# A change to a kernel

A Trainium2 kernel in raw Bass for eight cores. Each change is traced through the code before it is run; then its result is given, and at the end why.

## The inputs

From the reference program:

~~~python
kernel_name = 'mk_seq_postln_d1_jaxref_1024_1b75bf'
~~~

The reference program's inputs, by name, type and shape, before any split over the cores:

~~~text
L0_attn_x: float32 [8, 2048, 1024]
L0_attn_wq_w: float32 [1024, 1024]
L0_attn_wq_b: float32 [1024]
L0_attn_wk_w: float32 [1024, 1024]
L0_attn_wk_b: float32 [1024]
L0_attn_wv_w: float32 [1024, 1024]
L0_attn_wv_b: float32 [1024]
L0_attn_wo_w: float32 [1024, 1024]
L0_attn_wo_b: float32 [1024]
L0_ffn_wqkv: float32 [2, 1024, 1536]
L0_ffn_q_scale: float32 [2, 64]
L0_ffn_k_scale: float32 [2, 64]
L0_ffn_wo: float32 [2, 512, 1024]
L0_ffn_ln_g: float32 [2, 1024]
L0_ffn_ln_b: float32 [2, 1024]
L0_ffn_w1: float32 [2, 1024, 5460]
L0_ffn_b1: float32 [2, 5460]
L0_ffn_w2: float32 [2, 2730, 1024]
L0_ffn_b2: float32 [2, 1024]
~~~

## The kernel

This version passes the check below. Parts that the changes do not touch are left out, as marked.

~~~python
import contextlib
import collections
import itertools
import numpy as np
import ml_dtypes
import concourse.bass as bass
import concourse.mybir as mybir
from concourse.bass_utils import run_bass_kernel_spmd
F32 = mybir.dt.float32
BF16 = mybir.dt.bfloat16
AF = mybir.ActivationFunctionType
ALU = mybir.AluOpType
AX = mybir.AxisListType
BF = ml_dtypes.bfloat16
D = 1024
T = 2048
NT = T // 128
NF = D // 128
NP = 8
HD = 64
GSCALE = HD ** -0.5
LP = 4
WIN = 512
NW = T // WIN
HID = 2730
HIDP = 2816
NHC = HIDP // 128
QK_SCALE = 8.0
GOFF = 60.0
LOFF = 36.0
MASKED = -30000.0
SHUF_SWAP = [i ^ 1 for i in range(32)]
def _pair_perm():
    pp = np.empty(HD, np.int64)
    pp[0::2] = np.arange(32)
    pp[1::2] = np.arange(32) + 32
    return pp
def host_constants():
# ... lines 39 to 48 left out
    c["g_cos"] = np.tile(cos64, (2, 1)).astype(np.float32)
    c["g_sin"] = np.tile(sin64, (2, 1)).astype(np.float32)
# ... lines 51 to 57 left out
    def inter(even, odd):
        out = np.empty((64, T))
        out[0::2] = even; out[1::2] = odd
        return np.tile(out, (2, 1)).astype(np.float32)
# ... lines 62 to 75 left out
def prep_weights(inp):
# ... lines 77 to 79 left out
    def rows(a, k):
        m = a.shape[1]
        return np.ascontiguousarray(a.reshape(k, 128, m).transpose(1, 0, 2).reshape(128, k * m))
    def spread(v):
        return np.ascontiguousarray(np.broadcast_to(np.asarray(v).reshape(1, -1), (128, np.asarray(v).size)))
# ... lines 85 to 98 left out
    for l in range(2):
# ... lines 100 to 103 left out
        qs = np.tile(np.asarray(inp["L0_ffn_q_scale"][l])[perm], 2)
        ks = np.tile(np.asarray(inp["L0_ffn_k_scale"][l])[perm], 2)
# ... lines 106 to 123 left out
    def __init__(self):
        self.tr = self.qk = self.nk = self.mlp = self.w2 = None
        self.av, self.segs, self.done, self.ex = [], [], [], []
MM = {"V": 8, "K": 8, "Q": 8, "s": 1, "W": 8, "X": 8, "v": 8, "k": 8, "q": 8, "o": 4, "h": 8, "Y": 8}
PAIR_JOBS = [("K", 0), ("K", 1), ("s", 4), ("K", 2), ("s", 5), ("K", 3), ("s", 6), ("Q", 0), ("s", 7), ("Q", 1), ("s", 0),
             ("Q", 2), ("s", 1), ("Q", 3), ("s", 2), ("s", 3)]
LAYER_TILES = [[(4, 0, 0, 512)], [(5, 128, 0, 384), (7, 384, 384, 128)], [(6, 256, 0, 256), (1, 0, 256, 256)],
               [(3, 0, 0, 512)], [(2, 0, 0, 384), (0, 0, 384, 128)]]
def layer_units(w):
    if w > 0:
        return LAYER_TILES
    return [LAYER_TILES[0], LAYER_TILES[1], LAYER_TILES[2][:1]]
# ... lines 136 to 149 left out
    def bank(self, job):
        if self.wide:
            self.turn = (self.turn + 1) % 4
            return 4 + self.turn
        return 13 - max(6, self.banks[-1]) if self.banks else 6
    def now(self):
        return len(self.steps)
    def push(self, kind, l, a, b, ready=0):
        self.queue.append((ready, (kind, l, a, b)))
        self.queue.sort(key=lambda j: "ho".find(j[1][0]) % 3)
    def step(self, mm=0, qk=None, tr=None, mlp=None, w2=None, nk=None):
        s = Step()
        now = self.now()
# ... lines 163 to 202 left out
    def mm_left(self):
        return sum(2 if j[0] == "h" else MM[j[0]] for _, j in self.queue) + (self.open[2] - self.open[1] if self.open else 0)
    def follow(self, job, now):
        kind, l, a, b = job
# ... lines 207 to 216 left out
        elif kind in "kq":
# ... lines 218 to 220 left out
    def closed(self, n, now):
        kind, l, a, b = self.chunks[n]
        if kind == "g" and a == NP - 1:
            for t in range(4 * b, 4 * b + 4):
                for h in range(2):
                    self.push("W", 0, t, h, now + (8 if b < 3 else 4))
        elif kind == "l" and b == LP - 1 and a < NW - 1:
            for i in range(4):
                for h in range(2):
                    self.push("o", l, 4 * a + i, h, now + 3 + 4 * i)
# ... lines 231 to 276 left out
    def window_jobs(self, l, w):
        for c in range(LP):
            self.push("k", l, w, c)
            self.push("q", l, w, c)
            if c > 0 and c < 3:
                self.push("v", l, w, 2 * c - 2)
                self.push("v", l, w, 2 * c - 1)
    def norm(self, mm):
        if self.norms and self.norms[0][0] <= self.now():
            _, l, w, c = self.norms.pop(0)
            u = len(self.units)
            self.units.append((None, (l, w, c), False, False))
            self.later[self.now() + 1].append(("F", l, (w, c)))
            self.ended[("n", l, w, c)] = self.now()
            self.step(mm, nk=u)
# ... lines 292 to 348 left out
    def unit_ready(self, l, w, c):
        need = ("n", l, w, c)
        if self.wide and self.open is not None or ("v", l, w, 3) not in self.ended:
            return False
        return need in self.ended and self.ended[need] + 2 < self.now()
class Sems:
    def __init__(self, nc, es):
        self.nc, self.es = nc, es
    def add(self, *names):
        for n in names:
            self.__setattr__(n, self.es.enter_context(self.nc.semaphore(n)))
# ... lines 360 to 362 left out
    def __init__(self):
        self.n = 0
    def up(self):
        self.n += 1
        return 1
def build_nc():
    nc = bass.Bass("TRN2", target_bir_lowering=False)
    X = nc.dram_tensor("x", [T, D], F32, kind="ExternalInput").ap()
    OUT = nc.dram_tensor("out", [T, D], F32, kind="ExternalOutput").ap()
    dins = {}
    def din(name, shape, dt=F32):
        dins[name] = nc.dram_tensor(name, list(shape), dt, kind="ExternalInput").ap()
# ... lines 375 to 387 left out
    spill_x2 = nc.dram_tensor("spill_x2", [T, D], F32, kind="Internal").ap()
    spill_x3 = nc.dram_tensor("spill_x3", [T, D], F32, kind="Internal").ap()
    spill_x1 = [nc.dram_tensor(f"spill_x1{l}", [T + 1, D], F32, kind="Internal").ap() for l in range(2)]
    plan = Plan()
    JOBS, INDEX, UNITS, CHUNKS, STEPS = plan.jobs, plan.index, plan.units, plan.chunks, plan.steps
    before, last, evicted, nv, ns = [], {}, [], 0, 0
# ... lines 394 to 402 left out
    lchunk = {c[1:]: n for n, c in enumerate(CHUNKS) if c[0] == "l"}
    NU = len(UNITS)
# ... lines 405 to 413 left out
    NM = len(mlp_order[0])
    def mlp_pair(i):
        if i < 9:
            return i % 3, i - 3 if i >= 3 else None
        p = (i - 9) % 4
        if i - 9 >= 4:
            return p, i - 4
        return p, 6 + p if p < 3 else None
# ... lines 422 to 424 left out
    with es:
        KB = 1024
        base = 3
        arena = es.enter_context(nc.sbuf_tensor("ARENA", [128, (207 - base) * KB // 4], F32)).ap()
        s = Sems(nc, es)
        m = Mem()
        def at(kb, elems, dt, p0=0, pn=128):
            size = 4 if dt == F32 else 2
            e0 = int((kb - base) * KB) // size
            return arena.bitcast(dt)[p0:p0 + pn, e0:e0 + elems]
        def small(name, cols, dt=F32):
            return es.enter_context(nc.sbuf_tensor(name, [128, cols], dt)).ap()
# ... lines 437 to 453 left out
        PS = es.enter_context(nc.psum_tensor("PS", [128, 4096], F32)).ap()
        PSB = PS.bitcast(BF16)
        def bank(b, n=1):
            return PS[:, b * 512:(b + n) * 512]
        def bank16(b):
            return PSB[:, b * 1024:(b + 1) * 1024]
# ... lines 460 to 462 left out
        m.OT = [at(83 + 4 * c, T, BF16) for c in range(NP)]
# ... lines 464 to 479 left out
        m.RA = [at(187 + 4 * i, 512, F32) for i in range(2)]
        m.RB = [at(189 + 4 * i, 512, F32) for i in range(2)]
        m.R = [at(195 + 2 * i, 512, F32) for i in range(2)]
# ... lines 483 to 490 left out
        m.oT = [[at(101 + 4 * w + c, 512, BF16) for c in range(LP)] for w in range(2)]
        m.TR = [at(k, 512, F32) for k in (109, 111, 113, 123)]
        m.qT = [[at(115 + 4 * w + c, 512, BF16) for c in range(LP)] for w in range(2)]
        m.LB = at(125, D, F32)
        m.TAB = [at(k, 4 * 512, F32) for k in (59, 131, 139, 131)]
        m.SQL = [at(k, 512, BF16) for k in (179, 180, 129, 130)]
        m.HB = [at(163 + 2 * i, D, BF16) for i in range(2)]
        m.LG = at(167, D, F32)
        m.RI = at(199, D, F32)
        m.SR = [at(203 + i / 2, 128, F32) for i in range(2)]
        m.W1 = [at(35 + 4 * i, NF * 256, BF16) for i in range(4)]
        m.H2 = [[at(51 + 22 * b + c, 512, BF16) for c in range(NHC)] for b in range(NW)]
        m.W2 = at(139, NHC * D, BF16)
        m.XM = [at(183 + 4 * i, D, F32) for i in range(3)]
        m.B2 = at(195, D, F32)
        m.GL = [at(199 + 2 * i, 512, F32) for i in range(3)]
        m.XB2 = [at(199 + 2 * i, D, BF16) for i in range(2)]
        m.X2R = [at(35 + 4 * i, D, F32) for i in range(4)]
        s.add("D_c", "D_cs", "D_bv", "D_x0", "D_x1", "D_x2", "D_x3", "D_qk0", "D_qk1", "D_wv0", "D_wv1", "D_wo", "D_bo",
              "D_z", "D_lw", "D_lo", "D_lc", "D_sc", "D_tab0", "D_tab1", "D_tab2", "D_xr0", "D_xr1", "D_xr2", "D_xr3",
              "D_st0", "D_st1", "D_st2", "D_st3", "D_sh0", "D_sh1", "D_sh2", "D_sh3", "D_b2", "D_w10", "D_w11", "D_w12", "D_w13",
              "D_w2", "D_mx0", "D_mx1", "D_mx2", "D_ms0", "D_ms1", "D_ms2", "D_y0", "D_y1", "D_y2", "D_y3",
              "T_tr", "T_pj", "T_qk", "T_av", "T_a", "T_g", "T_w2",
              "S_xt", "S_exp", "S_pj", "S_sq", "S_ri", "S_rc", "S_rs", "S_gg", "S_own", "S_gel", "S_xb",
              "V_cst", "V_xc", "V_pj", "V_ra", "V_rb", "V_ta", "V_kq", "V_oe", "V_rs", "V_rc", "V_own", "V_g", "V_mv", "V_ln",
              "V_x0", "V_lb", "V_h2", "V_w2",
              "P_one", "P_kq", "P_sq", "P_ot", "P_xr", "P_xb", "P_tab", "P_ab", "P_own", "P_lone")
        D_x = [s.D_x0, s.D_x1, s.D_x2, s.D_x3]
        D_qk = [s.D_qk0, s.D_qk1]
        D_wv = [s.D_wv0, s.D_wv1]
        D_tab = [s.D_tab0, s.D_tab1, s.D_tab2, s.D_tab1]
        D_xr = [s.D_xr0, s.D_xr1, s.D_xr2, s.D_xr3]
        D_st = [s.D_st0, s.D_st1, s.D_st2, s.D_st3]
        D_sh = [s.D_sh0, s.D_sh1, s.D_sh2, s.D_sh3]
        D_w1 = [s.D_w10, s.D_w11, s.D_w12, s.D_w13]
        D_mx = [s.D_mx0, s.D_mx1, s.D_mx2]
        D_ms = [s.D_ms0, s.D_ms1, s.D_ms2]
        D_y = [s.D_y0, s.D_y1, s.D_y2, s.D_y3]
        P4 = [at(111, D, BF16), at(199, D, BF16), at(205, D, BF16)]
        def exps(u):
            kind, l, a, b = CHUNKS[UNITS[u][0]]
            if valued[u] % 4 < 3:
                return m.P[valued[u] % 4]
            return P4[2 if kind == "l" else int(a >= 4)]
        def job_done(e, *job):
            e.wait_ge(s.T_pj, INDEX[job] + 1)
        def job_evicted(e, g):
            eng, n = evicted[g]
            if eng == "V":
                e.wait_ge(s.V_pj, n)
            else:
                e.wait_ge(s.S_pj, n)
        rope = {j: r for r, j in enumerate(j for j in JOBS if j[0] in "KQ")}
        rope_job = {r: j for j, r in rope.items()}
        def rope_index(p, idx):
            return rope[("Q", 0, p, idx) if idx < 4 else ("K", 0, p, idx - 4)]
        def lrope(l, w, r):
            return 32 * l + 8 * w + r
        def tab_ready(e, l, w):
            e.wait_ge(D_tab[w], 16 * ((2 * l + 1 + (w == 3)) if w % 2 else l + 1))
        def ln_index(stage, t):
            return 16 * stage + t
        def after_w2(e, l):
            e.wait_ge(s.T_w2, 16 * (l + 1))
        def sync_program(e):
            for i in range(2):
                e.dma_start(out=m.XIN[i], in_=X[i * 128:(i + 1) * 128, :]).then_inc(D_x[i], 16)
            e.dma_start(out=ident, in_=dins["ident"]).then_inc(s.D_c, 16)
            e.dma_start(out=tri, in_=dins["tri"]).then_inc(s.D_c, 16)
            e.dma_start(out=ones2, in_=dins["ones2"]).then_inc(s.D_c, 16)
            e.dma_start(out=bqk, in_=dins["bqk"]).then_inc(s.D_c, 16)
            for i in range(2, 4):
                e.dma_start(out=m.XIN[i], in_=X[i * 128:(i + 1) * 128, :]).then_inc(D_x[i], 16)
            e.dma_start(out=m.BV, in_=dins["bv"]).then_inc(s.D_bv, 16)
            for l in range(2):
                e.dma_start(out=sc[l], in_=dins[f"l{l}_sc"]).then_inc(s.D_sc, 16)
                e.dma_start(out=m.SR[l], in_=dins[f"l{l}_sr"]).then_inc(s.D_sc, 16)
            e.dma_start(out=m.COS, in_=dins["g_cos"]).then_inc(s.D_cs, 16)
            e.dma_start(out=m.SIN, in_=dins["g_sin"]).then_inc(s.D_cs, 16)
            for i in range(4, NT):
                e.wait_ge(s.V_xc, i - 3)
                e.dma_start(out=m.XIN[i % 4], in_=X[i * 128:(i + 1) * 128, :]).then_inc(D_x[i % 4], 16)
            for l in range(2):
# ... lines 574 to 576 left out
            job_done(e, "Q", 0, NP - 1, 3)
            e.dma_start(out=m.BO, in_=dins["bo"]).then_inc(s.D_bo, 16)
            e.wait_ge(s.V_rb, 64)
            for t in range(4):
                e.dma_start(out=m.XR[t], in_=X[t * 128:(t + 1) * 128, :]).then_inc(D_xr[t], 16)
            for t in range(NT):
                e.wait_ge(s.V_ln, ln_index(0, t) + 1)
                e.dma_start(out=spill_x2[t * 128:(t + 1) * 128, :], in_=m.XR[t % 4]).then_inc(D_st[t % 4], 16)
                if t + 4 < NT:
# ... lines 586 to 594 left out
        def sync_layer(e, l):
# ... lines 596 to 602 left out
            if l == 0:
                e.wait_ge(s.V_pj, evicted[INDEX[("W", 0, 15, 1)]][1])
            else:
                e.wait_ge(s.V_h2, NM)
# ... lines 607 to 617 left out
            for w in range(NW):
                if w == 1:
                    e.wait_ge(s.P_ab, lrope(l, 1, 7) + 1)
                    e.dma_start(out=m.TAB[3], in_=dins["xpos"][3]).then_inc(D_tab[3], 16)
                for t in range(4 * w, 4 * w + 4):
                    e.wait_ge(s.V_pj, evicted[INDEX[("o", l, t, 1)]][1])
                    e.dma_start(out=spill_x1[l][t * 128 + 1:(t + 1) * 128 + 1, :], in_=m.XR[t % 4]).then_inc(D_st[t % 4], 16)
                    e.wait_ge(D_st[t % 4], 16 * (k0 + t // 4 + 1))
                    if t == 0:
                        e.wait_ge(s.D_z, 32)
                    e.dma_start(out=m.XR[t % 4][:, 512:1024], in_=spill_x1[l][t * 128:(t + 1) * 128, 512:1024]).then_inc(D_sh[t % 4], 16)
                    if 1 <= t and t + 3 < NT:
                        e.wait_ge(s.V_ln, ln_index(l + 1, t - 1) + 1)
                        if l == 1:
                            e.wait_ge(D_ms[(t + 3) % 3], 16 * ((t + 3) // 3 + 1))
                        e.dma_start(out=m.XR[(t - 1) % 4], in_=src[(t + 3) * 128:(t + 4) * 128, :]).then_inc(D_xr[(t - 1) % 4], 16)
            e.wait_ge(s.P_ot, 48 + 16 * l)
            e.dma_start(out=m.B2, in_=dins[f"l{l}_b2"]).then_inc(s.D_b2, 16)
            for t in range(3):
                e.dma_start(out=m.XM[t], in_=spill_x1[l][t * 128 + 1:(t + 1) * 128 + 1, :]).then_inc(D_mx[t], 16)
            if l == 1:
                e.wait_ge(s.T_g, 2 * NM)
                for t in range(4):
                    e.dma_start(out=m.X2R[t], in_=spill_x2[t * 128:(t + 1) * 128, :]).then_inc(D_y[t], 16)
            for t in range(NT):
                nst = 6 if t % 3 == 0 else 5
                if l == 0:
                    e.wait_ge(s.V_w2, t + 1)
                    if t == 5:
                        e.dma_start(out=m.TAB[0], in_=dins["xpos"][0]).then_inc(s.D_tab0, 16)
                    e.dma_start(out=spill_x3[t * 128:(t + 1) * 128, :], in_=m.XM[t % 3]).then_inc(D_ms[t % 3], 16)
                else:
                    e.wait_ge(s.V_ln, ln_index(3, t) + 1)
                    e.dma_start(out=OUT[t * 128:(t + 1) * 128, :], in_=m.XM[t % 3]).then_inc(D_ms[t % 3], 16)
                if t + 3 < NT:
# ... lines 653 to 659 left out
        def gpsimd_program(e):
            own, sq, xr, xb = Count(), Count(), Count(), Count()
            e.dma_start(out=m.WV[0], in_=dins["wv"][0]).then_inc(s.D_wv0, 16)
            e.dma_start(out=m.WQK[0], in_=dins["wqk"][0]).then_inc(s.D_qk0, 16)
            e.memset(m.Vall[:, :, 64:128], 1.0).then_inc(s.P_one, 1)
            e.dma_start(out=m.WV[1], in_=dins["wv"][1]).then_inc(s.D_wv1, 16)
            e.dma_start(out=m.WQK[1], in_=dins["wqk"][1]).then_inc(s.D_qk1, 16)
            normed = {}
            added = {}
            mtile = [0, 0]
            w1_next = [4, 4]
            for now, st in enumerate(STEPS):
                if st.qk is not None:
# ... lines 673 to 676 left out
                    if kind == "g" and a == NP - 1 and b == 0 and i == 6:
                        for t in range(4):
                            e.wait_ge(s.D_bo, 16)
                            e.wait_ge(D_xr[t], 16)
                            e.tensor_tensor(m.XR[t], m.XR[t], m.BO, ALU.add).then_inc(s.P_xr, xr.up())
                    if kind == "l" and b == 0 and i == 0 and a < NW - 1:
                        gpsimd_fold(e, l, a + 1)
                for g in st.done:
                    kind, l, a, b = JOBS[g]
                    if kind in "KQ":
                        r = rope[JOBS[g]]
                        dst = (m.KT if kind == "K" else m.QT)[a % 2][:, b * 512:(b + 1) * 512]
                        e.wait_ge(s.V_ra, r + 1)
                        e.wait_ge(s.V_rb, r + 1)
                        e.tensor_tensor(dst, m.TA[r % 2], m.TB[r % 2], ALU.add).then_inc(s.P_kq, 1)
                        if r >= 2:
                            k0, _, p0, c0 = rope_job[r - 2]
                            job_done(e, "s", 0, p0, c0 + (4 if k0 == "K" else 0))
                        e.wait_ge(s.P_kq, r + 1)
                        e.tensor_tensor(m.SQ[r % 2], dst, dst, ALU.mult).then_inc(s.P_sq, sq.up())
                    elif kind in "kq":
                        r = lrope(l, a, 2 * b + (kind == "q"))
                        tab = m.TAB[a][:, (1536 if kind == "k" else 512):(2048 if kind == "k" else 1024)]
                        e.wait_ge(s.V_ta, r + 1)
                        job_evicted(e, g)
                        e.wait_ge(s.P_tab, 8 * l + 2 * (a + 1))
                        if r >= 4:
                            e.wait_ge(s.V_kq, r - 3)
                        e.tensor_tensor(m.TR[r % 4], m.TB[r % 2], tab, ALU.mult).then_inc(s.P_own, own.up())
                        e.wait_ge(s.P_own, own.n)
                        e.tensor_tensor(m.TR[r % 4], m.TA[r % 2], m.TR[r % 4], ALU.add).then_inc(s.P_ab, 1)
                        if r % 32 == 7:
                            e.wait_ge(s.P_ab, r + 1)
                            e.dma_start(out=m.LO, in_=dins[f"l{l}_wo"]).then_inc(s.D_lo, 16)
                    elif kind == "W" and b == 1 and a == 15:
                        gpsimd_layer(e, 0)
                    if kind == "q" and a == NW - 1 and b == LP - 1:
                        for cc in range(4):
                            e.wait_ge(s.T_pj, g + 1)
                            e.dma_start(out=m.W1[cc], in_=dins[f"l{l}_w1"][cc]).then_inc(D_w1[cc], 16)
                for n in (UNITS[u][0] for u in st.av if UNITS[u][3]):
                    wait = 6 if CHUNKS[n][0] == "g" and n < 31 else 1
                    for h in range(2):
                        normed.setdefault(now + wait + (2 * h if wait > 1 else 0), []).append((n, h))
                for n, h in normed.pop(now, []):
                    kind, l, a, b = CHUNKS[n]
                    if kind == "g":
                        oa, ob = m.OT[a][0:64, b * 512:(b + 1) * 512], m.OT[a][64:128, b * 512:(b + 1) * 512]
                        e.wait_ge(s.V_rc, 4 * (n + 1))
                    else:
                        oa, ob = m.oT[a % 2][b][0:64, :], m.oT[a % 2][b][64:128, :]
                        if a >= 2:
                            job_done(e, "o", l, 4 * a - 5, 1)
                        e.wait_ge(s.S_rc, n - 32 + 1)
                    if h == 0:
                        e.tensor_tensor(oa, m.RA[n % 2][0:64, :], m.R[n % 2][0:64, :], ALU.mult).then_inc(s.P_own, own.up())
                    else:
                        e.wait_ge(s.P_own, own.n)
                        e.wait_ge(s.P_sq, sq.n)
                        e.wait_ge(s.P_xr, xr.n)
                        e.wait_ge(s.P_xb, xb.n)
                        e.tensor_tensor(ob, m.RB[n % 2][64:128, :], m.R[n % 2][64:128, :], ALU.mult).then_inc(s.P_ot, 1)
                        e.wait_ge(s.P_ot, n + 1)
                for what, stage, t in st.ex:
                    if what == "L2" and stage == 0:
                        e.wait_ge(s.V_ln, ln_index(0, t) + 1)
                        if t >= 2:
                            job_done(e, "X", 0, t - 2, 0)
                        e.tensor_copy(m.XB[t % 2], m.XR[t % 4]).then_inc(s.P_xb, xb.up())
                        if t + 4 < NT:
                            added.setdefault(now + 3, []).append(t + 4)
                for t in added.pop(now, []):
                    e.wait_ge(D_xr[t % 4], 16 * (t // 4 + 1))
                    e.tensor_tensor(m.XR[t % 4], m.XR[t % 4], m.BO, ALU.add).then_inc(s.P_xr, xr.up())
                if st.mlp is not None:
                    l, cc, b = st.mlp
# ... lines 753 to 764 left out
                if st.w2 is not None:
# ... lines 766 to 772 left out
                    if l == 0:
                        e.tensor_tensor(m.XM[t % 3], m.XM[t % 3], m.B2, ALU.add).then_inc(s.P_xr, 1)
                    else:
                        e.tensor_tensor(m.XM[t % 3], m.XM[t % 3], m.B2, ALU.add).then_inc(s.P_own, own.up())
                        e.wait_ge(D_y[t % 4], 16 * (t // 4 + 1))
                        e.wait_ge(s.P_own, own.n)
                        e.tensor_tensor(m.XM[t % 3], m.XM[t % 3], m.X2R[t % 4], ALU.add).then_inc(s.P_xr, 1)
                    if l == 0 and t == 5:
                        e.wait_ge(s.T_w2, 4)
# ... lines 782 to 784 left out
        def gpsimd_weights(e, p):
            if p + 2 < NP:
                job_done(e, "Q", 0, p, 3)
                e.dma_start(out=m.WQK[p % 2], in_=dins["wqk"][p + 2]).then_inc(D_qk[p % 2], 16)
            if p == 3:
                job_done(e, "V", 0, 15, 1)
                e.dma_start(out=m.WO, in_=dins["wo"]).then_inc(s.D_wo, 16)
            if p == 4:
                e.wait_ge(s.T_av, 256)
                e.dma_start(out=m.LQK, in_=dins["l0_wqk"]).then_inc(s.D_lw, 16)
                e.dma_start(out=m.LV, in_=dins["l0_wv"]).then_inc(s.D_lw, 16)
        def gpsimd_layer(e, l):
            if l == 0:
                job_done(e, "W", 0, 15, 1)
            else:
                after_w2(e, 0)
            gpsimd_fold(e, l, 0)
            e.memset(m.vall[:, :, 64:128], 1.0).then_inc(s.P_lone, 1)
        def gpsimd_fold(e, l, w):
            e.wait_ge(s.D_sc, 64)
            tab_ready(e, l, w)
            for k in (3, 1):
                tab = m.TAB[w][:, k * 512:(k + 1) * 512]
                e.tensor_scalar(tab, tab, sc[l][:, k:k + 1], None, ALU.mult).then_inc(s.P_tab, 1)
        def tensor_program(e):
            mtile = [0, 0]
            e.wait_ge(s.D_c, 64)
            for st in STEPS:
                if st.tr is not None:
                    i = st.tr
                    e.wait_ge(s.V_xc, i + 1)
                    if i >= 2:
                        e.wait_ge(s.S_xt, i - 1)
# ... lines 818 to 835 left out
        def tensor_scores(e, u):
            n, i, first, final = UNITS[u]
            kind, l, a, b = CHUNKS[n]
            S = bank(2 * (u % 2), 2)
# ... lines 840 to 865 left out
        def masked(w, i):
            if i == 0 or (i == 2 and w == 0):
                return [(0, 0, 128)]
            if i in (1, 2):
                return [(0, 0, 128), (384, 0 if i == 1 else 256, 128)]
            return [(384, 256, 128)] if i == 3 else [(256, 256, 256)]
        def tensor_sums(e, u):
            l, w, c = UNITS[u][1]
            S = bank(2 * (u % 2), 2)
            r = lrope(l, w, 2 * c)
            e.wait_ge(s.S_exp, u - 1)
            if u in layer_u0 and l == 1:
                e.wait_ge(s.V_w2, 16)
            e.wait_ge(s.S_sq, r + 2)
            e.matmul(S[:, 0:512], ones2, m.SQL[r % 4], start=True, stop=True)
            e.matmul(S[:, 512:1024], ones2, m.SQL[r % 4 + 1], start=True, stop=True).then_inc(s.T_qk, 1)
        def tensor_values(e, u):
            n, i, first, final = UNITS[u]
            kind, l, a, b = CHUNKS[n]
            P = exps(u)
            if first:
                e.wait_ge(s.V_oe, n)
                if kind == "l" and a == 0 and b == 0:
                    for g in wide_last[l]:
# ... lines 890 to 913 left out
        def tensor_job(e, g, m0, m1):
# ... lines 915 to 917 left out
            if m0 == 0:
                if before[g] is not None:
                    job_evicted(e, before[g])
                if plan.banks[g] < 6:
                    if l == 0:
                        e.wait_ge(s.V_oe, 32)
                    else:
                        e.wait_ge(s.V_w2, 16)
# ... lines 926 to 944 left out
            elif kind == "W":
                if m0 == 0:
                    e.wait_ge(s.P_ot, 28 + a // 4 + 1)
                    e.wait_ge(s.D_wo, 16)
                for c in range(m0, m1):
                    k = e.matmul(out, m.OT[c][:, a * 128:(a + 1) * 128], m.WO[:, c * D + b * 512:c * D + (b + 1) * 512],
                                 start=c == 0, stop=c == 7)
            elif kind in "XhY":
                if m0 == 0:
                    if kind == "X":
                        e.wait_ge(s.P_xb, a + 1)
                    elif kind == "h":
                        e.wait_ge(s.V_ln, ln_index(l + 1, a) + 1)
                    else:
                        e.wait_ge(s.S_xb, a + 1)
# ... lines 960 to 964 left out
                    k = e.transpose(out16[:, c * 128:(c + 1) * 128], src[:, c * 128:(c + 1) * 128], ident)
            elif kind in "vkq":
                if m0 == 0:
                    job_evicted(e, INDEX[("X" if l == 0 else "Y", 0, 4 * a + 3, 0)])
                    e.wait_ge(s.V_x0, l + 1)
                    e.wait_ge(s.D_lw, 32 * (l + 1))
                for c in range(m0, m1):
                    if kind == "v":
                        k = e.matmul(out, m.XW[a][:, c, b * 128:(b + 1) * 128], m.LV[:, c * 512:(c + 1) * 512],
                                     start=c == 0, stop=c == 7)
                    else:
                        col = c * D + b * 128 + (512 if kind == "k" else 0)
                        k = e.matmul(out, m.LQK[:, col:col + 128], m.XW[a][:, c, :], start=c == 0, stop=c == 7)
            elif kind == "o":
                if m0 == 0:
                    e.wait_ge(s.P_ot, lchunk[(l, a // 4, LP - 1)] + 1)
                    e.wait_ge(s.D_lo, 16 * (l + 1))
                for c in range(m0, m1):
                    k = e.matmul(out, m.oT[(a // 4) % 2][c][:, (a % 4) * 128:(a % 4 + 1) * 128],
                                 m.LO[:, c * D + b * 512:c * D + (b + 1) * 512], start=c == 0, stop=c == 3)
            if m1 == MM[kind]:
                k.then_inc(s.T_pj, 1)
        def tensor_hidden(e, l, i, cc, b):
            p, prev = mlp_pair(i)
            if i < 3:
                e.wait_ge(s.S_exp, layer_u1[l])
                e.wait_ge(s.V_oe, lchunk[(l, NW - 1, LP - 1)] + 1)
            if i == 12:
                job_evicted(e, INDEX[("h", l, 14, 0)])
                job_evicted(e, INDEX[("h", l, 15, 0)])
            if b == 0 or i < 9 or cc < 3:
# ... lines 996 to 1012 left out
                e.wait_ge(s.V_h2, NM * (l + 1))
            if t < 3:
                e.wait_ge(s.S_gel, NM * l + mlp_last[t] + 1)
                e.wait_ge(s.V_h2, NM * l + mlp_last[t] + 1)
            else:
                e.wait_ge(s.V_w2, 16 * l + t - 2)
            for cc in range(NHC):
                for h in range(2):
                    k = e.matmul(bank(2 * (t % 3) + h), m.H2[t // 4][cc][:, (t % 4) * 128:(t % 4 + 1) * 128],
                                 m.W2[:, cc * D + h * 512:cc * D + (h + 1) * 512], start=cc == 0, stop=cc == NHC - 1)
            k.then_inc(s.T_w2, 1)
        def vector_program(e):
            own = Count()
            guard = Count()
            mtile = [0, 0]
            sums, recips = {}, {}
            e.memset(tiny, 1e-30).then_inc(s.V_cst, 1)
            e.memset(eps, 1e-5).then_inc(s.V_cst, 1)
            for now, st in enumerate(STEPS):
                if st.tr is not None:
                    i = st.tr
                    e.wait_ge(D_x[i % 4], 16 * (i // 4 + 1))
                    if i >= 3:
                        e.wait_ge(s.T_tr, i - 2)
                    e.tensor_copy(m.XC[i % 3], m.XIN[i % 4]).then_inc(s.V_xc, 1)
                for u in (u for u in st.av if UNITS[u][3]):
                    n = UNITS[u][0]
                    e.wait_ge(s.T_av, valued[u] + 1)
                    if n >= 2:
                        e.wait_ge(s.P_ot, n - 1)
                    e.tensor_copy(m.RAB[n % 2], bank(4, 2)).then_inc(s.V_oe, 1)
                if st.qk == 0:
                    for l in range(2):
                        vector_bound(e, l, own)
                for g in st.done:
                    vector_job(e, g, own)
                for n in (UNITS[u][0] for u in st.av if UNITS[u][3]):
                    if CHUNKS[n][0] == "g":
                        last = n == 31
                        sums.setdefault(now + (0 if last else 1), []).append(n)
                        for k in range(4):
                            recips.setdefault(now + (0 if last else 2 + k), []).append((n, k))
                for n in sums.pop(now, []):
                    p = n % 2
                    e.wait_ge(s.V_oe, n + 1)
                    e.tensor_copy(m.R[p][0:64, :], m.RA[p][64:128, :]).then_inc(s.V_rs, 1)
                    e.tensor_copy(m.R[p][64:128, :], m.RB[p][0:64, :]).then_inc(s.V_rs, 1)
                for n, k in recips.pop(now, []):
                    r = m.R[n % 2][:, k * 128:(k + 1) * 128]
                    e.wait_ge(s.V_rs, 2 * (n + 1))
                    e.reciprocal(r, r).then_inc(s.V_rc, 1)
                for what, a, b in st.ex:
                    if what == "G1":
                        p = b
                        x = mx[p % 2]
                        e.wait_ge(s.V_pj, evicted[INDEX[("s", 0, p, 3)]][1])
                        e.reduce_max(mk, x[:, 4:8], axis=AX.X).then_inc(s.V_g, guard.up())
                        e.wait_ge(s.V_g, guard.n)
                        e.tensor_scalar(gprod, x[:, 0:4], mk, None, ALU.mult).then_inc(s.V_g, guard.up())
                        e.wait_ge(s.V_g, guard.n)
                        e.tensor_copy(gsw[0:64, :], gprod[64:128, :]).then_inc(s.V_g, guard.up())
                        e.tensor_copy(gsw[64:128, :], gprod[0:64, :]).then_inc(s.V_g, guard.up())
                        e.wait_ge(s.V_g, guard.n)
                        e.tensor_tensor(gc, gprod, gsw, ALU.max).then_inc(s.V_g, guard.up())
                    elif what == "G2":
                        e.wait_ge(s.S_gg, 2 * (b + 1))
                        e.tensor_scalar(gbias[b % 2], gc, -1.01 * GSCALE, GOFF, ALU.mult, ALU.add).then_inc(s.V_g, guard.up())
                    elif what == "F":
                        vector_final(e, a, *b)
# ... lines 1082 to 1085 left out
                if st.mlp is not None:
# ... lines 1087 to 1096 left out
                    e.scalar_tensor_tensor(m.H2[b][cc], bank(2 * mlp_pair(i)[0]), b1c[:, cc:cc + 1], m.GL[j % 3],
                                           ALU.add, ALU.mult).then_inc(s.V_h2, 1)
                if st.w2 is not None:
                    l, t = st.w2
                    e.wait_ge(s.T_w2, 16 * l + t + 1)
                    e.wait_ge(s.P_xr, 16 + 16 * l + t + 1)
                    e.tensor_tensor(m.XM[t % 3], bank(2 * (t % 3), 2), m.XM[t % 3], ALU.add).then_inc(s.V_w2, 1)
                    if l == 1:
                        e.wait_ge(s.V_w2, 16 + t + 1)
                        for h in range(2):
                            e.bn_stats(stats[t % 4][:, 6 * h:6 * h + 6], m.XM[t % 3][:, h * 512:(h + 1) * 512]).then_inc(s.V_own, own.up())
                    if l == 0 and t == NT - 1:
                        vector_layer(e, 1)
        def vector_layer(e, l):
            if l == 0:
                job_done(e, "Q", 0, NP - 1, 3)
            else:
                e.wait_ge(s.T_g, NM)
            e.memset(m.XW[0][:, 4:8, 0:1], 0.0).then_inc(s.V_x0, 1)
        def vector_bound(e, l, own):
            e.wait_ge(s.D_sc, 64)
            for k in range(2):
                e.reduce_max(lm[:, k:k + 1], m.SR[l][:, 64 * k:64 * k + 64], axis=AX.X,
                             apply_absolute_value=True).then_inc(s.V_own, own.up())
            e.wait_ge(s.V_own, own.n)
            e.tensor_tensor(lbias[l], lm[:, 0:1], lm[:, 1:2], ALU.mult).then_inc(s.V_own, own.up())
            e.wait_ge(s.V_own, own.n)
            e.tensor_scalar(lbias[l], lbias[l], -1.02 * QK_SCALE, LOFF, ALU.mult, ALU.add).then_inc(s.V_lb, 1)
        def vector_mean(e, stage, t, own):
            k = ln_index(stage, t)
            st = stats[t % 4]
            if stage in (1, 2):
                e.wait_ge(D_sh[t % 4], 16 * (4 * (stage - 1) + t // 4 + 1))
                e.bn_stats(st[:, 6:12], m.XR[t % 4][:, 512:1024]).then_inc(s.V_own, own.up())
            e.wait_ge(s.V_own, own.n)
            if k >= 4:
                e.wait_ge(s.V_ln, k - 3)
            e.bn_aggr(mv[t % 4], st).then_inc(s.V_mv, 1)
        def vector_norm(e, stage, t, own):
            k = ln_index(stage, t)
            e.wait_ge(s.S_rs, k + 1)
            if stage in (0, 3):
                z = m.XR[t % 4] if stage == 0 else m.XM[t % 3]
                e.scalar_tensor_tensor(nmr[t % 4], mv[t % 4][:, 0:1], -1.0, rstd[t % 4], ALU.mult, ALU.mult).then_inc(s.V_own, own.up())
                e.wait_ge(s.V_own, own.n)
                e.tensor_scalar(z, z, rstd[t % 4], nmr[t % 4], ALU.mult, ALU.add).then_inc(s.V_ln, 1)
                return
            l = stage - 1
            e.wait_ge(s.D_lc, 48 * (l + 1))
            e.wait_ge(s.V_ln, k)
            e.scalar_tensor_tensor(m.LNT, m.XR[t % 4], mv[t % 4][:, 0:1], m.LG, ALU.subtract, ALU.mult).then_inc(s.V_own, own.up())
            e.wait_ge(s.V_own, own.n)
            if t >= 2:
                job_done(e, "h", l, t - 2, 0)
            e.scalar_tensor_tensor(m.HB[t % 2], m.LNT, rstd[t % 4], m.LB, ALU.mult, ALU.add).then_inc(s.V_ln, 1)
        def vector_job(e, g, own):
            kind, l, a, b = JOBS[g]
# ... lines 1154 to 1158 left out
            if kind in "kq":
# ... lines 1160 to 1165 left out
                if r >= 2:
                    e.wait_ge(s.P_ab, r - 1)
                    e.wait_ge(s.S_sq, r - 1)
                e.scalar_tensor_tensor(m.TA[r % 2], src, sc[l][:, k:k + 1], tab, ALU.mult, ALU.mult).then_inc(s.V_ta, 1)
                e.stream_shuffle(m.TB[r % 2], src, SHUF_SWAP).then_inc(s.V_pj, 1)
                return
            if kind == "V":
                if a == 0 and b == 0:
                    e.wait_ge(s.D_bv, 16)
                for k in range(4):
                    p = 4 * b + k
                    dst = m.V[p][a].rearrange("p (h c) -> p h c", c=64)[:, 0::2, :]
                    i = e.tensor_tensor(dst, src[:, k * 128:(k + 1) * 128].rearrange("p (h c) -> p h c", h=2),
                                        m.BV[:, p * 128:(p + 1) * 128].rearrange("p (h c) -> p h c", h=2), ALU.add)
                i.then_inc(s.V_pj, 1)
            elif kind in "KQ":
                r = rope[JOBS[g]]
                b0 = (16 if kind == "K" else 0) + a
                cols = slice(b * 512, (b + 1) * 512)
                if r == 0:
                    e.wait_ge(s.D_cs, 32)
                if r >= 2:
                    e.wait_ge(s.P_kq, r - 1)
                e.scalar_tensor_tensor(m.TA[r % 2], src, bqk[:, b0:b0 + 1], m.COS[:, cols], ALU.add, ALU.mult).then_inc(s.V_ra, 1)
                e.stream_shuffle(m.TB[r % 2], src, SHUF_SWAP).then_inc(s.V_pj, 1)
                e.wait_ge(s.V_pj, evicted[g][1])
                e.scalar_tensor_tensor(m.TB[r % 2], m.TB[r % 2], bqk[:, b0 + 8:b0 + 9], m.SIN[:, cols],
                                       ALU.add, ALU.mult).then_inc(s.V_rb, 1)
            elif kind == "s":
                e.reduce_max(mx[a % 2][:, b:b + 1], src, axis=AX.X).then_inc(s.V_pj, 1)
            elif kind == "W":
                z = m.XR[a % 4][:, b * 512:(b + 1) * 512]
                e.wait_ge(s.P_xr, a + 1)
                e.tensor_tensor(z, src, z, ALU.add).then_inc(s.V_pj, 1)
                e.wait_ge(s.V_pj, evicted[g][1])
                e.bn_stats(stats[a % 4][:, 6 * b:6 * b + 6], z).then_inc(s.V_own, own.up())
            elif kind == "X":
                w, i = divmod(a, 4)
# ... lines 1204 to 1207 left out
                if i < 3:
                    e.tensor_copy(m.XW[w][:, 4:8, i * 128 + 1:(i + 1) * 128 + 1], t3[:, 4:8, :]).then_inc(s.V_pj, 1)
                else:
                    if w < NW - 1:
                        e.tensor_copy(m.XW[w + 1][:, 4:8, 0:1], t3[:, 4:8, 127:128])
                    e.tensor_copy(m.XW[w][:, 4:8, i * 128 + 1:(i + 1) * 128], t3[:, 4:8, 0:127]).then_inc(s.V_pj, 1)
            elif kind == "v":
                if a == 3:
                    e.wait_ge(s.T_av, valued[units_of[lchunk[(l, 2, 0)]]])
                k = e.tensor_copy(m.vT[a % 3][b].rearrange("p (q h c) -> p q h c", q=4, c=64)[:, :, 0::2, :],
                                  src.rearrange("p (q h c) -> p q h c", q=4, h=2))
                k.then_inc(s.V_pj, 1)
            elif kind == "o":
                z = m.XR[a % 4][:, b * 512:(b + 1) * 512]
                e.wait_ge(D_xr[a % 4], 16 * (4 + 4 * l + a // 4 + 1))
                e.tensor_tensor(z, src, z, ALU.add).then_inc(s.V_pj, 1)
                if b == 0:
                    e.wait_ge(s.V_pj, evicted[g][1])
                    e.bn_stats(stats[a % 4][:, 0:6], z).then_inc(s.V_own, own.up())
        def vector_final(e, l, w, c):
            e.wait_ge(s.S_ri, sums_of.index(sum_unit[(l, w, c)]) + 1)
            for i, dst in enumerate((m.kT[w % 3][c], m.qT[w % 2][c])):
                r = lrope(l, w, 2 * c + i)
                e.wait_ge(s.P_ab, r + 1)
                e.scalar_tensor_tensor(dst, m.RI[:, 512 * i:512 * i + 512], 1e12, m.TR[r % 4], ALU.min, ALU.mult).then_inc(s.V_kq, 1)
        def scalar_program(e):
            own = Count()
            gg = Count()
            mtile = [0, 0]
            closed = []
            e.wait_ge(s.V_cst, 2)
            for st in STEPS:
                if st.tr is not None:
# ... lines 1241 to 1244 left out
                if st.qk is not None:
# ... lines 1246 to 1250 left out
                    if kind == "g" and i == 3:
                        if CHUNKS[n] == ("g", 0, 0, 0):
                            e.wait_ge(s.S_xt, NT)
                        if CHUNKS[n] == ("g", 0, 4, 0):
                            e.wait_ge(s.V_pj, evicted[INDEX[("V", 0, NT - 1, 1)]][1])
                    if kind == "g":
                        if first:
                            e.wait_ge(s.V_g, 6 * (a + 1))
                        e.wait_ge(s.T_qk, u + 1)
                        e.activation(exps(u), bank(2 * (u % 2), 2), AF.Exp, bias=gbias[a % 2][:, b:b + 1],
# ... lines 1261 to 1272 left out
                if st.nk is not None:
                    u = st.nk
                    l, w, c = UNITS[u][1]
                    r = lrope(l, w, 2 * c)
                    e.wait_ge(s.V_kq, r)
                    if l == 1 and r == 32:
                        job_done(e, "Y", 0, NT - 1, 0)
                    e.wait_ge(s.T_qk, u + 1)
                    e.activation(m.RI, bank(2 * (u % 2), 2), AF.Ln, bias=tiny).then_inc(s.S_exp, 1)
                    e.wait_ge(s.S_exp, u + 1)
                    e.activation(m.RI, m.RI, AF.Exp, scale=-0.5).then_inc(s.S_ri, 1)
                for what, l, job in st.ex:
                    if what == "SQ":
                        r = lrope(l, job[2], 2 * job[3] + (job[0] == "q"))
                        if r >= 4:
                            k = r - 4
                            e.wait_ge(s.T_qk, sum_unit[(k // 32, k % 32 // 8, k % 8 // 2)] + 1)
                        job_evicted(e, INDEX[job])
                        e.activation(m.SQL[r % 4], m.TB[r % 2], AF.Square).then_inc(s.S_sq, 1)
                for g in st.done:
                    scalar_job(e, g, own)
                for n in closed:
                    p = n % 2
                    e.wait_ge(s.V_oe, n + 1)
                    e.wait_ge(s.P_ot, n - 1)
                    e.activation(m.R[p][0:64, :], m.RA[p][64:128, :], AF.Ln).then_inc(s.S_own, own.up())
                    e.activation(m.R[p][64:128, :], m.RB[p][0:64, :], AF.Ln).then_inc(s.S_own, own.up())
                    e.wait_ge(s.S_own, own.n)
                    e.activation(m.R[p], m.R[p], AF.Exp, scale=-1.0).then_inc(s.S_rc, 1)
                closed = [UNITS[u][0] for u in st.av if UNITS[u][3] and CHUNKS[UNITS[u][0]][0] == "l"]
                for what, a, b in st.ex:
                    if what == "G1":
                        e.wait_ge(s.V_g, 6 * b + 5)
                        e.activation(gc, gc, AF.Ln, bias=tiny).then_inc(s.S_gg, gg.up())
                        e.wait_ge(s.S_gg, gg.n)
                        e.activation(gc, gc, AF.Exp, scale=0.5).then_inc(s.S_gg, gg.up())
                    elif what == "L1":
                        k = ln_index(a, b)
                        e.wait_ge(s.V_mv, k + 1)
                        e.activation(rstd[b % 4], mv[b % 4][:, 1:2], AF.Ln, bias=eps).then_inc(s.S_own, own.up())
                        e.wait_ge(s.S_own, own.n)
                        e.activation(rstd[b % 4], rstd[b % 4], AF.Exp, scale=-0.5).then_inc(s.S_rs, 1)
                if st.mlp is not None:
# ... lines 1316 to 1319 left out
                    if i == 0:
                        e.wait_ge(s.D_lc, 48 * (l + 1))
                        e.wait_ge(s.V_kq, 32 * (l + 1))
                    e.wait_ge(s.T_g, j + 1)
                    if j >= 3:
# ... lines 1325 to 1377 left out
~~~

## The check

Each version is built for the chip and then run in the instruction-level simulator with its race detector on. The run must end, and the outputs must be finite and agree with the reference within bounds. A version can fail by a data race, a semaphore race, a deadlock, NaN or inf, wrong values, a read of memory that it has not written, or a refusal by the build. The simulator fills memory that was never written with NaN and refuses most reads of bytes that still belong to an earlier tile. The race detector takes semaphore waits and drains, with what follows from them, as order. Queue order serves between TensorE's matmuls and transposes, except in the row-tile case below; on another engine it does not order a compute instruction's write after an earlier compute instruction's read, whatever the distance. It also counts as data races, when nothing orders them, two engines on one PSUM bank and 32-partition quadrant, reads included; two matmuls from different row tiles of one tiling mode into one bank and quadrant; and two Pool instructions in which different Q7 cores both read or both write the same 16 partitions, the cores being counted from each operand's start partition. A wait on an engine's compute instruction covers its earlier compute instructions. Most reads of SBUF or PSUM bytes last written under another tensor's name are refused, padding included.

## Change 1, to the kernel above

~~~diff
--- before.py
+++ after.py
@@ -506,13 +506,13 @@
         m.GL = [at(199 + 2 * i, 512, F32) for i in range(3)]
         m.XB2 = [at(199 + 2 * i, D, BF16) for i in range(2)]
         m.X2R = [at(35 + 4 * i, D, F32) for i in range(4)]
-        s.add("D_c", "D_cs", "D_bv", "D_x0", "D_x1", "D_x2", "D_x3", "D_qk0", "D_qk1", "D_wv0", "D_wv1", "D_wo", "D_bo",
+        s.add("D_id", "D_c", "D_cs", "D_bv", "D_x0", "D_x1", "D_x2", "D_x3", "D_qk0", "D_qk1", "D_wv0", "D_wv1", "D_wo", "D_bo",
               "D_z", "D_lw", "D_lo", "D_lc", "D_sc", "D_tab0", "D_tab1", "D_tab2", "D_xr0", "D_xr1", "D_xr2", "D_xr3",
               "D_st0", "D_st1", "D_st2", "D_st3", "D_sh0", "D_sh1", "D_sh2", "D_sh3", "D_b2", "D_w10", "D_w11", "D_w12", "D_w13",
               "D_w2", "D_mx0", "D_mx1", "D_mx2", "D_ms0", "D_ms1", "D_ms2", "D_y0", "D_y1", "D_y2", "D_y3",
               "T_tr", "T_pj", "T_qk", "T_av", "T_a", "T_g", "T_w2",
               "S_xt", "S_exp", "S_pj", "S_sq", "S_ri", "S_rc", "S_rs", "S_gg", "S_own", "S_gel", "S_xb",
-              "V_cst", "V_xc", "V_pj", "V_ra", "V_rb", "V_ta", "V_kq", "V_oe", "V_rs", "V_rc", "V_own", "V_g", "V_mv", "V_ln",
+              "V_cst", "V_xc", "V_pj", "V_ra", "V_rb", "V_ta", "V_kq", "V_oe", "V_rs", "V_rc", "V_ot", "V_own", "V_g", "V_mv", "V_ln",
               "V_x0", "V_lb", "V_h2", "V_w2",
               "P_one", "P_kq", "P_sq", "P_ot", "P_xr", "P_xb", "P_tab", "P_ab", "P_own", "P_lone")
         D_x = [s.D_x0, s.D_x1, s.D_x2, s.D_x3]
@@ -548,6 +548,11 @@
             return 32 * l + 8 * w + r
         def tab_ready(e, l, w):
             e.wait_ge(D_tab[w], 16 * ((2 * l + 1 + (w == 3)) if w % 2 else l + 1))
+        def sums_used(e, n):
+            if n < 32:
+                e.wait_ge(s.P_ot, n + 1)
+            else:
+                e.wait_ge(s.V_ot, n - 31)
         def ln_index(stage, t):
             return 16 * stage + t
         def after_w2(e, l):
@@ -631,7 +636,7 @@
                         if l == 1:
                             e.wait_ge(D_ms[(t + 3) % 3], 16 * ((t + 3) // 3 + 1))
                         e.dma_start(out=m.XR[(t - 1) % 4], in_=src[(t + 3) * 128:(t + 4) * 128, :]).then_inc(D_xr[(t - 1) % 4], 16)
-            e.wait_ge(s.P_ot, 48 + 16 * l)
+            sums_used(e, 47 + 16 * l)
             e.dma_start(out=m.B2, in_=dins[f"l{l}_b2"]).then_inc(s.D_b2, 16)
             for t in range(3):
                 e.dma_start(out=m.XM[t], in_=spill_x1[l][t * 128 + 1:(t + 1) * 128 + 1, :]).then_inc(D_mx[t], 16)
@@ -714,20 +719,14 @@
                         for cc in range(4):
                             e.wait_ge(s.T_pj, g + 1)
                             e.dma_start(out=m.W1[cc], in_=dins[f"l{l}_w1"][cc]).then_inc(D_w1[cc], 16)
-                for n in (UNITS[u][0] for u in st.av if UNITS[u][3]):
-                    wait = 6 if CHUNKS[n][0] == "g" and n < 31 else 1
+                for n in (UNITS[u][0] for u in st.av if UNITS[u][3] and CHUNKS[UNITS[u][0]][0] == "g"):
+                    wait = 6 if n < 31 else 1
                     for h in range(2):
                         normed.setdefault(now + wait + (2 * h if wait > 1 else 0), []).append((n, h))
                 for n, h in normed.pop(now, []):
                     kind, l, a, b = CHUNKS[n]
-                    if kind == "g":
-                        oa, ob = m.OT[a][0:64, b * 512:(b + 1) * 512], m.OT[a][64:128, b * 512:(b + 1) * 512]
-                        e.wait_ge(s.V_rc, 4 * (n + 1))
-                    else:
-                        oa, ob = m.oT[a % 2][b][0:64, :], m.oT[a % 2][b][64:128, :]
-                        if a >= 2:
-                            job_done(e, "o", l, 4 * a - 5, 1)
-                        e.wait_ge(s.S_rc, n - 32 + 1)
+                    oa, ob = m.OT[a][0:64, b * 512:(b + 1) * 512], m.OT[a][64:128, b * 512:(b + 1) * 512]
+                    e.wait_ge(s.V_rc, 4 * (n + 1))
                     if h == 0:
                         e.tensor_tensor(oa, m.RA[n % 2][0:64, :], m.R[n % 2][0:64, :], ALU.mult).then_inc(s.P_own, own.up())
                     else:
@@ -977,7 +976,7 @@
                         k = e.matmul(out, m.LQK[:, col:col + 128], m.XW[a][:, c, :], start=c == 0, stop=c == 7)
             elif kind == "o":
                 if m0 == 0:
-                    e.wait_ge(s.P_ot, lchunk[(l, a // 4, LP - 1)] + 1)
+                    sums_used(e, lchunk[(l, a // 4, LP - 1)])
                     e.wait_ge(s.D_lo, 16 * (l + 1))
                 for c in range(m0, m1):
                     k = e.matmul(out, m.oT[(a // 4) % 2][c][:, (a % 4) * 128:(a % 4 + 1) * 128],
@@ -1025,7 +1024,7 @@
             own = Count()
             guard = Count()
             mtile = [0, 0]
-            sums, recips = {}, {}
+            sums, recips, outs = {}, {}, {}
             e.memset(tiny, 1e-30).then_inc(s.V_cst, 1)
             e.memset(eps, 1e-5).then_inc(s.V_cst, 1)
             for now, st in enumerate(STEPS):
@@ -1035,12 +1034,22 @@
                     if i >= 3:
                         e.wait_ge(s.T_tr, i - 2)
                     e.tensor_copy(m.XC[i % 3], m.XIN[i % 4]).then_inc(s.V_xc, 1)
+                for n in outs.pop(now, []):
+                    kind, l, a, b = CHUNKS[n]
+                    if a >= 2:
+                        job_done(e, "o", l, 4 * a - 5, 1)
+                    e.wait_ge(s.S_rc, n - 31)
+                    e.tensor_tensor(m.oT[a % 2][b][0:64, :], m.RA[n % 2][0:64, :], m.R[n % 2][0:64, :], ALU.mult)
+                    e.tensor_tensor(m.oT[a % 2][b][64:128, :], m.RB[n % 2][64:128, :], m.R[n % 2][64:128, :],
+                                    ALU.mult).then_inc(s.V_ot, 1)
                 for u in (u for u in st.av if UNITS[u][3]):
                     n = UNITS[u][0]
                     e.wait_ge(s.T_av, valued[u] + 1)
                     if n >= 2:
-                        e.wait_ge(s.P_ot, n - 1)
+                        sums_used(e, n - 2)
                     e.tensor_copy(m.RAB[n % 2], bank(4, 2)).then_inc(s.V_oe, 1)
+                    if CHUNKS[n][0] == "l":
+                        outs.setdefault(now + (1 if CHUNKS[n][2:] == (NW - 1, LP - 1) else 2), []).append(n)
                 if st.qk == 0:
                     for l in range(2):
                         vector_bound(e, l, own)
@@ -1294,7 +1303,7 @@
                 for n in closed:
                     p = n % 2
                     e.wait_ge(s.V_oe, n + 1)
-                    e.wait_ge(s.P_ot, n - 1)
+                    sums_used(e, n - 2)
                     e.activation(m.R[p][0:64, :], m.RA[p][64:128, :], AF.Ln).then_inc(s.S_own, own.up())
                     e.activation(m.R[p][64:128, :], m.RB[p][0:64, :], AF.Ln).then_inc(s.S_own, own.up())
                     e.wait_ge(s.S_own, own.n)
~~~

### Trace

1. The diff, hunk by hunk.
- Semaphores: `D_id` and `V_ot` are added.
- `sums_used(e, n)`: waits `P_ot >= n + 1` for n < 32, otherwise `V_ot >= n - 31`.
- `sync_layer`: the wait before the `B2` and `XM` loads becomes `sums_used(e, 47 + 16 * l)`.
- `gpsimd_program`: `normed` is kept for "g" chunks only; the "l" products go, with their `S_rc`, "o" `job_done` and `P_own`/`P_sq`/`P_xr`/`P_xb` waits.
- `tensor_job`, kind "o": waits through `sums_used`.
- `vector_program`: an `outs` dictionary; two `tensor_tensor` products into `m.oT`; the `RAB` copy waits through `sums_used`; scheduling is at now+2, or now+1 for (w, c) = (3, 3).
- `scalar_program`: `closed` waits through `sums_used`.

2. Names and budget. `D_id` has no increment and no wait in the diff. The named list stays near 110, against the 256 semaphores on the core that the Trainium skill gives on its overview page, of which some are reserved. No buffer is added, so space does not move.

3. Count mapping. "g" chunks are n = 0..31: the code tests `n == 31` as the last one, and `S_rc` used `n - 32 + 1`. Layer 0 "l" chunks are 32..47 and layer 1 chunks are 48..63. Vector increments `V_ot` once per chunk, on the second product. After n = 32 it is 1; after 47 it is 16; after 63 it is 32. `sums_used(47)` asks for 16 and `sums_used(63)` asks for 32. At the seam, n = 33 asks for `sums_used(31)`, which is `P_ot >= 32`; Pool reaches that with its last "g" chunk. n = 34 asks for `V_ot >= 1`. "W" waits `28 + a // 4 + 1`, at most 32, which Pool still supplies. The printed P_ot waits above 32 were the old sync, "o", `RAB` and scalar ones, and all four are rewritten. Some lines of `tensor_values` and `sync_layer` are left out and cannot be read for others.

4. Legality of the products. Inputs are `m.RA[n % 2][0:64, :]` with `m.R[n % 2][0:64, :]`, then `m.RB[...][64:128, :]` with `m.R[...][64:128, :]`. Both inputs start at partition 0 in the first, and both at 64 in the second. The Trainium skill's Vector page warns about two SBUF inputs that start in different quadrants; here they share one. FP32 inputs with a bf16 SBUF output are an ordinary elementwise form.

5. Are the inputs ready? For n = 32, Vector copies PSUM into `RAB[0]` and raises `V_oe` to 33. Scalar, in the next step, waits `V_oe >= 33`, writes `R[0]` in two Ln halves, waits on itself, and exponentiates with `S_rc` = 1. Vector then waits `S_rc >= n - 31` = 1. That single wait orders the whole of `R[0]` and, through Scalar's `V_oe` wait, Vector's own earlier `RAB` write. The skill's warning that a Vector read after a Vector write is not safe by queue order is met by this cross-engine wait.

6. Reuse of `RAB` and `R`. For n = 34 the copy into `RAB[0]` waits `V_ot >= 1`, and Scalar's write of `R[0]` waits the same. The first product has no increment; is it covered? The second product carries `V_ot`, and a wait on an engine's compute instruction covers its earlier compute instructions. For n = 32 the copy waits `P_ot >= 31`, covering chunk 30's Pool reads.

7. Writes of `oT`. With a = 2, `job_done(e, "o", l, 4 * a - 5, 1)` names tile 3, the last of window 0; a = 3 names tile 7. Those cover the TensorE reads of the reused half. With a = 0 or 1 in layer 0, bytes 101 to 108 KB overlap `OT[4]` to `OT[6]`; "W" jobs read those, and Vector evicted "W" 15 before the layer. In layer 1 the same bytes lie in `H2[2]` (95 to 116 KB); Vector waited `T_w2 >= 16 * l + t + 1` through t = 15 in layer 0 before going on. Old layer-0 "o" reads are covered by Vector's own "o" evictions.

8. Can the sync load overwrite live data? `XM` spans 183 to 194 KB and `B2` 195 to 198 KB, over `RAB` and `R`. The load waits `V_ot >= 16`, then 32, which is the last reader. Pool's older "g" reads reach sync transitively, because Vector's n = 33 copy waited `P_ot >= 32`.

9. Vector issue order, as a deadlock question. Does the wait for chunk n-2 ever precede its producer on the Vector queue? A chunk closing at step s has its product at the start of step s+2, ahead of that step's `RAB` copies. Window 0 has three units a chunk and later windows five, as `layer_units` gives, so chunk n+2 closes several units later. `S_rc` comes from Scalar's step s+1, whose SQ and eviction waits use Vector work of step s+1 or earlier, ahead of the product.

10. The last chunk uses now+1. Vector opens step s+1 waiting on `S_rc`, which Scalar issues in s+1 after its `st.done` jobs. A cycle needs a Scalar job of s+1 that depends on Vector work later in s+1. All "k" and "q" squares are past by then, and an "h" transpose waits a `V_ln` that should have been issued earlier. The placement of jobs lies in `step`, partly left out, so this closes on probability rather than proof. The removed Pool form also waited for `S_rc` at s+1, so step s+1 existed and the product is not dropped.

11. The moved `job_done` on Vector: could tile 3's "o" job be issued after Vector's wait, while needing a Vector eviction? Window 0's "o" jobs are ready at close +3, +7, +11 and +15, and `push` sorts "o" ahead of "k", "q" and "v". Window 1's four chunks have twenty units and (2, 0) five more, so around twenty-five units pass before that product. The margin is wide, though the exact steps are unseen.

12. What Pool loses. `own.n` is a running count, so dropping the "l" increments leaves later `P_own` waits consistent. Pool's "k"/"q" work keeps `V_ta`, `job_evicted`, `P_tab` and `V_kq`. The fold keeps `tab_ready`; the `LO` load keeps `P_ab`; the `W1` load keeps `T_pj`. None of these printed accesses rested on the removed `S_rc` wait. MLP lines of Pool are partly left out.

13. Weighing. No printed access is left unordered and no count is unreachable. The riskiest new access is Vector's write into `m.oT` from `RA` and `R`, closed by `e.wait_ge(s.S_rc, n - 31)` together with the "o" `job_done`. The remaining risk is a stall of Vector at the last chunk, or a lost transitive order in an unseen line. The forecast is a pass.

Verdict before the run: it passes the check (chance of passing: 82 in 100).

### Result

The version passed the check. It also gave the right result on a Trainium2 chip.

## Why change 1 passed

A near version deadlocked:

~~~text
DeadlockException: Deadlock detected!
simulate(): machine quiescent with 5 timeline(s) still parked — deadlock:
  Core 0: PE waits for DVE, DVE waits for PE.
  Core 0: PE is stuck at I-8972 (EventSemaphore, just before kernel.py:982): V_ot (Sem178) is 15 and must be >= 16. DVE I-18010 (TensorTensor, kernel.py:1067) would add 1, but comes 11 instructions after I-17999, where DVE is stuck; 16 more instructions would add to it.
  Core 0: DVE is stuck at I-17999 (EventSemaphore, just before kernel.py:1232): T_pj (Sem151) is 291 and must be >= 292. PE I-8977 (Matmult, kernel.py:982) would add 1, but comes 5 instructions after I-8972, where PE is stuck; 124 more instructions would add to it.
[cut]
~~~

From that version to this one:

~~~diff
--- before.py
+++ after.py
@@ -1035,4 +1035,12 @@
                         e.wait_ge(s.T_tr, i - 2)
                     e.tensor_copy(m.XC[i % 3], m.XIN[i % 4]).then_inc(s.V_xc, 1)
+                for n in outs.pop(now, []):
+                    kind, l, a, b = CHUNKS[n]
+                    if a >= 2:
+                        job_done(e, "o", l, 4 * a - 5, 1)
+                    e.wait_ge(s.S_rc, n - 31)
+                    e.tensor_tensor(m.oT[a % 2][b][0:64, :], m.RA[n % 2][0:64, :], m.R[n % 2][0:64, :], ALU.mult)
+                    e.tensor_tensor(m.oT[a % 2][b][64:128, :], m.RB[n % 2][64:128, :], m.R[n % 2][64:128, :],
+                                    ALU.mult).then_inc(s.V_ot, 1)
                 for u in (u for u in st.av if UNITS[u][3]):
                     n = UNITS[u][0]
@@ -1042,5 +1050,5 @@
                     e.tensor_copy(m.RAB[n % 2], bank(4, 2)).then_inc(s.V_oe, 1)
                     if CHUNKS[n][0] == "l":
-                        outs.setdefault(now + 2, []).append(n)
+                        outs.setdefault(now + (1 if CHUNKS[n][2:] == (NW - 1, LP - 1) else 2), []).append(n)
                 if st.qk == 0:
                     for l in range(2):
@@ -1059,12 +1067,4 @@
                     e.tensor_copy(m.R[p][0:64, :], m.RA[p][64:128, :]).then_inc(s.V_rs, 1)
                     e.tensor_copy(m.R[p][64:128, :], m.RB[p][0:64, :]).then_inc(s.V_rs, 1)
-                for n in outs.pop(now, []):
-                    kind, l, a, b = CHUNKS[n]
-                    if a >= 2:
-                        job_done(e, "o", l, 4 * a - 5, 1)
-                    e.wait_ge(s.S_rc, n - 31)
-                    e.tensor_tensor(m.oT[a % 2][b][0:64, :], m.RA[n % 2][0:64, :], m.R[n % 2][0:64, :], ALU.mult)
-                    e.tensor_tensor(m.oT[a % 2][b][64:128, :], m.RB[n % 2][64:128, :], m.R[n % 2][64:128, :],
-                                    ALU.mult).then_inc(s.V_ot, 1)
                 for n, k in recips.pop(now, []):
                     r = m.R[n % 2][:, k * 128:(k + 1) * 128]
~~~

The easiest break is the last window's "o" output. Its PE wait is `sums_used(e, lchunk[(l, a // 4, LP - 1)])`, which for chunk 47 means `V_ot` at least 16. The product that raises `V_ot` to 16 is now on Vector, the queue that also evicts the "o" jobs. Vector takes its instructions in order, so the product must precede any wait for an "o" result that needs it.

The near version popped `outs` after the `for g in st.done:` loop and always at `now + 2`. Its message fits. PE I-8972 wants `V_ot` 16 and sees 15. Vector waits at I-17999 for `T_pj` 292, which PE I-8977 would give. The product I-18010 stands 11 instructions behind that wait. By the diff's line numbers, kernel.py:1232 is `e.tensor_tensor(z, src, z, ALU.add)` in the "o" branch of `vector_job`, and kernel.py:982 is the "o" matmul, so I-17999 is the eviction of an "o" job.

The passing version pops `outs` before the jobs of the step and uses `now + 1` for the chunk with `CHUNKS[n][2:] == (NW - 1, LP - 1)`, so the product leads. Whether either edit alone would do is not run. The deciding rule, in-order issue against a circular wait, comes from the code and the message.

The trace in hindsight. The forecast was right, but the trace did not reach the risk that the near run shows. Step 9 asked only about the n-2 waits and the `S_rc` wait, and step 10 only about Scalar jobs and "h" transposes. Neither tested Vector's own "o" eviction in `st.done` against the product's place. Step 13 named "a stall of Vector at the last chunk" but not this cause of one.

Step 2 is false: "near 110"; the `s.add` list holds 97 names with the change, so the budget conclusion stands. Step 3 is also incomplete: besides its four, the printed `P_ot` waits above 32 included Pool's own `e.wait_ge(s.P_ot, n + 1)`, which is not rewritten but now serves "g" chunks only and so asks for at most 32.

Steps 10 and 11 rested on job placement in lines left out; step 10 closed "on probability rather than proof". The result settles both doubts for this schedule. Otherwise the counts in steps 3, 5, 6 and 7 agree with the code.

To carry over. When a product moves onto an engine that also evicts the results depending on it, check in that engine's program order that the product is issued before the first such eviction wait, the last window included.
